# A change to a kernel

A Trainium2 kernel in Tile. Each change is traced through the code before it is run; then its result is given, and at the end why.

## The inputs

From the reference program:

~~~python
kernel_name = 'mk_conv_attn_hybrid_d4_conv_nhwc96_1f976d'
~~~

The reference program's inputs, by name, type and shape:

~~~text
x: float32 [4, 64, 64, 96]
L0_conv_in_proj_w: float32 [384, 96]
L0_conv_conv_w: float32 [192, 1, 3, 3]
L0_conv_conv_b: float32 [192]
L0_conv_x_proj_weight: float32 [4, 38, 192]
L0_conv_dt_projs_weight: float32 [4, 192, 6]
L0_conv_dt_projs_bias: float32 [4, 192]
L0_conv_A_logs: float32 [768, 16]
L0_conv_Ds: float32 [768]
L0_conv_out_norm_w: float32 [192]
L0_conv_out_norm_b: float32 [192]
L0_conv_out_proj_w: float32 [96, 192]
L1_conv_in_proj_w: float32 [768, 192]
L1_conv_conv_w: float32 [384, 1, 3, 3]
L1_conv_conv_b: float32 [384]
L1_conv_x_proj_w: float32 [4, 44, 384]
L1_conv_dt_w: float32 [4, 384, 12]
L1_conv_dt_b: float32 [4, 384]
L1_conv_A_logs: float32 [1536, 16]
L1_conv_Ds: float32 [1536]
L1_conv_out_norm_w: float32 [384]
L1_conv_out_norm_b: float32 [384]
L1_conv_out_proj_w: float32 [192, 384]
L2_attn_Wqkv: float32 [96, 288]
L2_attn_bqkv: float32 [288]
L2_attn_Wff: float32 [96, 96]
L2_attn_bff: float32 [96]
L2_ffn_W1: float32 [384, 96]
L2_ffn_b1: float32 [384]
L2_ffn_W2: float32 [96, 384]
L2_ffn_b2: float32 [96]
L3_attn_Wqkv: float32 [96, 288]
L3_attn_bqkv: float32 [288]
L3_attn_Wff: float32 [96, 96]
L3_attn_bff: float32 [96]
L3_ffn_W1: float32 [384, 96]
L3_ffn_b1: float32 [384]
L3_ffn_W2: float32 [96, 384]
L3_ffn_b2: float32 [96]
~~~

## The kernel

This version passes the check below. Parts that the changes do not touch are left out, as marked.

~~~python
from contextlib import ExitStack
import concourse.bass as bass
import concourse.tile as tile
from concourse import mybir
F32 = mybir.dt.float32
F16 = mybir.dt.float16
F8 = mybir.dt.float8e5
AF = mybir.ActivationFunctionType
ALU = mybir.AluOpType
AX = mybir.AxisListType
PSUM = bass.MemoryType.PSUM
DRAM = bass.MemoryType.DRAM
ET = mybir.EngineType
IN_ORDER = {ET.PE, ET.DVE, ET.Activation, ET.Pool}
NB, HH, WW, CH = 4, 64, 64, 96
LTOK = HH * WW
WF = WW // 2 + 1
NST = 16
C, P = 3, 128
SM = 512
LATE, BURST = "late", "burst"
RATES = [0.67, 1.37, 2.22, 1.62, 1.62, 1.62]
EXP_LN = "natural_log_exp_and_others"
class Cfg:
    def __init__(self, pre, NI, KI, NR, nat, R, parts, rows, segs, eps):
        self.pre = pre
        self.NI, self.PI, self.KI = NI, P // NI, KI
        self.DI = C * self.PI
        self.NR, self.L, self.nat = NR, NR * 64, nat
        self.R, self.M = R, R + 2 * NST
        self.parts = parts
        self.rows = [(sum(rows[:i]), n) for i, n in enumerate(rows)]
        self.segs = [(sum(segs[:i]), n) for i, n in enumerate(segs)]
        self.eps = eps
CFG0 = Cfg("l0", 2, 1, HH, 0, 6, [(0, 32), (32, 64)], [8] * 8, [512] * 8, 1e-5)
CFG1 = Cfg("l1", 1, 2, WF, 1, 12, [(0, WF)], [8, 8, 6, 6, 5], [512, 512, 384, 384, 320], 1e-5)
def spread(flat, n, inner):
    return flat.rearrange("p (r i) -> p i r", i=inner)
class Env:
    def __init__(self, tc, psum):
        self.tc, self.nc, self.psum = tc, tc.nc, psum
        self.later, self.task, self.wants = [], None, None
    def defer(self, fn):
        self.later.append(fn)
    def pool(self, name):
        return self.tc.tile_pool(name=name, bufs=1, reuse_waits="tile")
    def start(self, task):
        self.finish()
        self.task, self.wants = task, None
    def step(self, kind):
        later, self.later = self.later, []
        for fn in later:
            fn()
        if self.task is None or self.wants not in (None, kind):
            return False
        try:
            self.wants = next(self.task)
        except StopIteration:
            assert not self.later
            self.task = None
        return True
    def finish(self):
        while self.task is not None:
            self.step(self.wants)
class Block:
    def __init__(self, tc, pool, cfg, w, ident, dram):
        self.tc, self.nc, self.cfg, self.dram, self.w = tc, tc.nc, cfg, dram, w
        self.ident = ident
        nc = tc.nc
        def load(name, shape, src=None):
            t = pool.tile(list(shape), F32, name=f"{cfg.pre}_{name}", tag=f"{cfg.pre}{name}")
            nc.sync.dma_start(out=t, in_=w[name] if src is None else src)
            return t
        self.xpw = load("xpw", (P, C, 4, cfg.NI * cfg.M))
        self.dtw = load("dtw", (cfg.NI * cfg.M, 4, C * P))
        self.dtb = load("dtb", (P, C, 4))
        self.conv_b = load("conv_b", (P, C))
        self.lnw = load("lnw", (P, C))
        self.lnb = load("lnb", (P, C))
        self.mean_w = load("mean_w", (P, P))
        self.A = load("alog", (P, C, 4, NST))
        nc.scalar.activation(self.A, self.A, AF.Exp)
        nc.vector.tensor_scalar(self.A, self.A, -1.0, None, ALU.mult)
        self.eps = pool.tile([P, 1], F32, name=cfg.pre + "_eps", tag=cfg.pre + "eps")
        nc.vector.memset(self.eps, cfg.eps)
        self.skip = pool.tile([P, C, P], F32, name=cfg.pre + "_skip", tag=cfg.pre + "skip")
        self.diag = dram.tile([P, C, 9, P], F32, name=cfg.pre + "_diagd", tag=cfg.pre + "diagd")
        with tc.tile_pool(name=cfg.pre + "ini", bufs=1) as ip:
            ds = ip.tile([P, C, 4], F32, name=cfg.pre + "_ds", tag="ds")
            nc.sync.dma_start(out=ds, in_=w["ds"])
            dsum = ip.tile([P, C], F32, name=cfg.pre + "_dsum", tag="dsum")
            nc.vector.tensor_reduce(dsum, ds, AX.X, ALU.add)
            convw = ip.tile([P, C, 9], F32, name=cfg.pre + "_convw", tag="convw")
            nc.sync.dma_start(out=convw, in_=w["conv_w"])
            for c in range(C):
                nc.vector.tensor_scalar(self.skip[:, c, :], ident, dsum[:, c : c + 1], None, ALU.mult)
                diag = ip.tile([P, 9, P], F32, name=f"{cfg.pre}_diag{c}", tag="diag", bufs=2)
                for t in range(9):
                    nc.vector.tensor_scalar(diag[:, t, :], ident, convw[:, c, t : t + 1], None, ALU.mult)
                nc.sync.dma_start(out=self.diag[:, c], in_=diag)
    def dram_tile(self, name, shape, g, bufs=2):
        pre = self.cfg.pre
        return self.dram.tile(list(shape), F32, name=f"{pre}_{name}_{g}", tag=f"{pre}{name}", bufs=bufs)
    def in_proj(self, out, wi, half, xin, n):
        cfg = self.cfg
        for i in range(cfg.NI):
            for ki in range(cfg.KI):
                self.nc.tensor.matmul(
                    out[i * cfg.PI : (i + 1) * cfg.PI, :n],
                    wi[:, ki, half, :],
                    xin[:, max(i, ki), :n],
                    start=(ki == 0),
                    stop=(ki == cfg.KI - 1),
                )
    def project(self, E, g, xf, out):
        nc, tc, cfg = self.nc, self.tc, self.cfg
        L, NR = cfg.L, cfg.NR
        u = [self.dram_tile(f"u{j}", (P, C, L), g) for j in range(2)]
        gz = self.dram_tile("gz", (P, C, L), g)
        out.update(u=u, gz=gz)
        PR = max(b - a for a, b in cfg.parts)
        with E.pool(f"{cfg.pre}pj{g}") as sp:
            for c in range(C):
                diag = sp.tile([P, 9, P], F32, name=f"{cfg.pre}_dg_{g}_{c}", tag="diag")
                nc.sync.dma_start(out=diag, in_=self.diag[:, c])
                wi = sp.tile([CH, cfg.KI, 2, cfg.PI], F32, name=f"{cfg.pre}_wi_{g}_{c}", tag="wi", bufs=2)
                nc.sync.dma_start(out=wi, in_=self.w["inw"][:, :, :, c, :])
                for p0, p1 in cfg.parts:
                    nm = f"{cfg.pre}_{g}_{c}_{p0}"
                    pr = p1 - p0
                    def load(r, n, what):
                        x = sp.tile([CH, 2, 512], F32, name=f"xi{what}_{nm}_{r}", tag="xin", bufs=2)
                        nc.sync.dma_start(out=x[:, :, : n * 64], in_=xf[:, :, r * 64 : (r + n) * 64])
                        return x
                    def visits(blocks, half, done):
                        nxt = load(*blocks[0], half)
                        for b, (r, n) in enumerate(blocks):
                            x, nxt = nxt, load(*blocks[b + 1], half) if b + 1 < len(blocks) else None
                            pi = E.psum(f"pi{half}_{nm}_{r}")
                            self.in_proj(pi, wi, half, x, n * 64)
                            E.defer(lambda r=r, n=n, pi=pi: done(r, n, pi))
                            yield
                    pad = sp.tile([P, PR + 2, 66], F32, name=f"pad_{nm}", tag="pad")
                    nc.gpsimd.memset(pad[:, : pr + 2, 0:1], 0.0)
                    nc.gpsimd.memset(pad[:, : pr + 2, 65:66], 0.0)
                    if p0 == 0:
                        nc.gpsimd.memset(pad[:, 0, :], 0.0)
                    if p1 == NR:
                        nc.gpsimd.memset(pad[:, pr + 1, :], 0.0)
                    def to_pad(r, n, pi):
                        nc.scalar.copy(
                            pad[:, r - p0 + 1 : r - p0 + 1 + n, 1:65],
                            pi[:, : n * 64].rearrange("p (r w) -> p r w", w=64),
                        )
                    lo, hi = max(p0 - 1, 0), min(p1 + 1, NR)
                    blocks = [(r, min(8, hi - r)) for r in range(lo, hi, 8)]
                    if blocks[-1][1] < 4 and len(blocks) > 1:
                        cut = hi - lo
                        k = len(blocks)
# ... lines 160 to 162 left out
                    uh = sp.tile([P, PR * 64], F32, name=f"uh_{nm}", tag="h", bufs=2)
                    def to_u(r, n, pc):
                        nc.scalar.activation(
                            uh[:, (r - p0) * 64 : (r - p0 + n) * 64], pc[:, : n * 64], AF.Identity,
                            bias=self.conv_b[:, c : c + 1],
                        )
# ... lines 169 to 190 left out
                    ut = sp.tile([P, 64, PR], F32, name=f"ut_{nm}", tag="h", bufs=2)
                    for w in range(0, 64, 8):
                        yield LATE
                        nc.gpsimd.tensor_copy(
                            ut[:, w : w + 8, :pr],
                            uh[:, : pr * 64].rearrange("p (r w) -> p w r", w=64)[:, w : w + 8, :],
# ... lines 197 to 201 left out
                    zh = sp.tile([P, PR * 64], F32, name=f"zh_{nm}", tag="h", bufs=2)
                    def to_z(r, n, pz):
                        nc.scalar.copy(zh[:, (r - p0) * 64 : (r - p0 + n) * 64], pz[:, : n * 64])
                    yield from visits([(r, n) for r, n in cfg.rows if p0 <= r < p1], 1, to_z)
                    yield BURST
# ... lines 207 to 210 left out
    def gated(self, E, g, io, out_proj):
# ... lines 212 to 214 left out
        with E.pool(f"{cfg.pre}nm{g}") as sp:
            wo = sp.tile([P, C, self.w["wo"].shape[2]], F32, name=f"{cfg.pre}_wo_{g}", tag="wo")
            nc.sync.dma_start(out=wo, in_=self.w["wo"])
            tiles = [
                (b, i, r + i, min(2, n - i)) for b, (r, n) in enumerate(cfg.rows) for i in range(0, n, 2)
            ]
            def load(b, i, r, n):
                nm = f"{cfg.pre}_{g}_{r}"
                yt = sp.tile([P, 2, 2, C * P], F32, name=f"yt_{nm}", tag="yt", bufs=2)
                nc.sync.dma_start(
                    out=yt[: n * 64, 0], in_=yn[:, r * 64 : (r + n) * 64, :].rearrange("k t c -> t k c")
                )
                for m in range(n):
                    nc.sync.dma_start(out=yt[m * 64 : (m + 1) * 64, 1], in_=yo[r + m])
                ut = sp.tile([P, C, P], F32, name=f"ut_{nm}", tag="ut", bufs=2)
                nc.sync.dma_start(out=ut[:, :, : n * 64], in_=u[:, :, r * 64 : (r + n) * 64])
                return yt, ut
# ... lines 232 to 234 left out
            for b, (r, nr) in enumerate(cfg.rows):
                n = nr * 64
                nm = f"{cfg.pre}_{g}_{r}"
                z = sp.tile([P, C, 512], F32, name=f"zb_{nm}", tag="zb")
                nc.sync.dma_start(out=z[:, :, :n], in_=gz[:, :, r * 64 : r * 64 + n])
                y = sp.tile([P, C, 512], F32, name=f"yb_{nm}", tag="yb")
                for i in range(0, nr, 2):
                    m = min(2, nr - i) * 64
                    yt, ut = nxt
                    more = next(todo, None)
                    nxt = load(*more) if more else None
                    ps = E.psum(f"py_{nm}_{i}")[:, : C * P].rearrange("p (c t) -> p c t", c=C)
                    for c in range(C):
# ... lines 248 to 251 left out
                    for c in range(C):
                        for k in range(4):
                            nc.tensor.matmul(
# ... lines 255 to 257 left out
                                start=False,
                                stop=(c == C - 1 and k == 3),
                                is_transpose=True,
                            )
                        if c < C - 1:
                            yield
                    E.defer(lambda i=i, m=m, ps=ps, y=y: nc.scalar.copy(y[:, :, i * 64 : i * 64 + m], ps[:, :, :m]))
                    yield
                pm = E.psum(f"pm_{nm}")
# ... lines 267 to 273 left out
                sq = sp.tile([P, C, 512], F32, name=f"sq_{nm}", tag="sq")
# ... lines 275 to 281 left out
                ln = sp.tile([P, 512], F32, name=f"ln_{nm}", tag="ln")
# ... lines 283 to 296 left out
class Phase:
    def __init__(self, blk, g, io, side, rate):
        self.blk, self.g, self.io, self.side, self.rate = blk, g, io, side, rate
class Seg:
    def __init__(self, ph, k, a, S, first, last):
        self.ph, self.blk, self.cfg = ph, ph.blk, ph.blk.cfg
        self.k, self.a, self.S, self.first, self.last = k, a, S, first, last
        self.rev = k >= 2
        self.nm = f"{self.cfg.pre}_{ph.g}_{k}_{a}"
        self.blocks = [(t, min(P, S - t)) for t in range(0, S, P)]
        full = S // P
        self.runs = [(0, full, P)] + ([(full, full + 1, S % P)] if S % P else [])
        self.bx, self.b, self.c = {}, {}, {}
class Step:
    def __init__(self, z, q, c):
        self.z, self.q, self.c = z, q, c
        self.nm = f"{z.nm}_{q}_{c}"
def scans(tc, ctx, phases, ident):
    nc = tc.nc
    NBK = SM // P
    NQ = NST // 4
    sp = ctx.enter_context(tc.tile_pool(name="scan", bufs=1))
    ps = ctx.enter_context(tc.tile_pool(name="scanps", bufs=1, space=PSUM))
    E = Env(tc, lambda name: ps.tile([P, 512], F32, name=name, tag="ms"))
    segs = []
    for ph in phases:
        for k in (0, 2, 1, 3):
            order = ph.blk.cfg.segs[::-1] if k >= 2 else ph.blk.cfg.segs
            segs += [Seg(ph, k, a, S, i == 0, i == len(order) - 1) for i, (a, S) in enumerate(order)]
    def prepare(z):
        blk, cfg, k, S, nm = z.blk, z.cfg, z.k, z.S, z.nm
        rows = cfg.NI * cfg.M
        def room():
            return ps.tile([P, 512], F32, name=f"pp_{nm}", tag="pp")
        z.u = u = sp.tile([P, C, SM], F32, name=f"us_{nm}", tag="us")
        nc.sync.dma_start(out=u[:, :, :S], in_=z.ph.io["u"][k % 2][:, :, z.a : z.a + S])
        z.xd = blk.dram_tile("xd", (rows, SM), nm, bufs=4)
        yield
        yield
        px = room()
        for c in range(C):
            nc.tensor.matmul(px[:rows, :S], blk.xpw[:, c, k, :], u[:, c, :S], start=(c == 0), stop=(c == C - 1))
        yield
        xs = sp.tile([P, SM], F32, name=f"xs_{nm}", tag="xs", bufs=2)
        nc.scalar.copy(xs[:rows, :S], px[:rows, :S])
        nc.sync.dma_start(out=z.xd[:, :S], in_=xs[:rows, :S])
        yield
        z.delta = sp.tile([P, C, SM], F32, name=f"delta_{nm}", tag="delta", bufs=2)
        for c in range(C):
            pd = room()
            nc.tensor.matmul(pd[:, :S], blk.dtw[:, k, c * P : (c + 1) * P], xs[:rows, :S], start=True, stop=True)
            yield
            nc.scalar.activation(z.delta[:, c, :S], pd[:, :S], AF.Identity, bias=blk.dtb[:, c, k : k + 1])
        yield BURST
        nc.scalar.activation(z.delta[:, :, :S], z.delta[:, :, :S], AF.Softplus)
        nc.scalar.preload_act_table_set(EXP_LN)
        yield
        pb = room()
        pbv = pb[:, : NBK * rows].rearrange("p (b m) -> p b m", b=NBK)
        for i, (t, n) in enumerate(z.blocks):
            nc.tensor.transpose(pbv[:n, i, :], xs[:rows, t : t + n], ident[:rows, :rows])
        z.bt = sp.tile([P, NBK, rows], F32, name=f"bt_{nm}", tag=f"bt{cfg.pre}", bufs=2)
        yield
        for lo, hi, n in z.runs:
            nc.scalar.copy(z.bt[:n, lo:hi, :], pbv[:n, lo:hi, :])
        yield
        yield
        z.du = sp.tile([P, C, SM], F32, name=f"du_{nm}", tag="du", bufs=2)
        nc.vector.tensor_tensor(z.du[:, :, :S], z.delta[:, :, :S], u[:, :, :S], ALU.mult)
        yield
        z.dut = sp.tile([P, NBK, C, P], F32, name=f"dut_{nm}", tag="dut", bufs=2)
        for c in range(C):
            pt = room().rearrange("p (b d) -> p b d", b=NBK)
            for i, (t, n) in enumerate(z.blocks):
                nc.tensor.transpose(pt[:n, i, :], z.du[:, c, t : t + n], ident)
            yield
            for lo, hi, n in z.runs:
                nc.scalar.copy(z.dut[:n, lo:hi, c], pt[:n, lo:hi, :])
    def broadcast(z, n, what):
        cfg, S = z.cfg, z.S
        NI, PI = cfg.NI, cfg.PI
        t = sp.tile([P, 2, SM], F32, name=f"bc{what}_{z.nm}_{n}", tag=f"bc{what}", bufs=2 + 2 * what)
        for i in range(NI):
            r = i * cfg.M + cfg.R + what * NST + n
            nc.sync.dma_start(
                out=t[i * PI : (i + 1) * PI, :, :S],
                in_=z.xd[r : r + 2, :S].rearrange("(o n) l -> o n l", o=1).to_broadcast([PI, 2, S]),
            )
        return t
    def fetch(z, q):
        z.c[q] = [broadcast(z, 4 * q + 2 * j, 1) for j in range(2)]
        z.b[q] = broadcast(z, 4 * q + 2, 0)
    def make_bx(z, q):
        NI, PI, M, R = z.cfg.NI, z.cfg.PI, z.cfg.M, z.cfg.R
        for j in range(2):
            t = sp.tile([P, NBK, C, P], F32, name=f"bx_{z.nm}_{q}_{j}", tag="bx", bufs=4)
            z.bx[q, j] = t
            for b, (_, n) in enumerate(z.blocks):
                for i in range(NI):
                    m = i * M + R + 4 * q + j
                    ch = slice(i * PI, (i + 1) * PI)
                    nc.scalar.activation(
                        t[:n, b, :, ch], z.dut[:n, b, :, ch], AF.Copy, scale=z.bt[:n, b, m : m + 1]
                    )
                    yield
    def take(gen, n):
        for _ in range(n):
            next(gen, None)
    def drain(gen):
        for _ in gen:
            pass
    def room(st, j):
        return ps.tile([P, 512], F32, name=f"ab_{st.nm}_{j}", tag="ab", bufs=3)
    def transposed(st, j):
        pb = room(st, j)
        for b, (t, n) in enumerate(st.z.blocks):
            nc.tensor.transpose(pb[:, t : t + n], st.z.bx[st.q, j][:n, b, st.c], ident[:n, :n])
        return pb
    def exp(out, st, n):
        z = st.z
        nc.scalar.activation(
            out, z.delta[:, st.c, : z.S], AF.Exp, scale=z.blk.A[:, st.c, z.k, n : n + 1]
        )
    def front_x(st):
        st.ax = sp.tile([P, 2, SM], F32, name=f"ax_{st.nm}", tag="ax", bufs=2)
        for j in range(2):
            exp(st.ax[:, j, : st.z.S], st, 4 * st.q + j)
    def front_y(st, j):
        st.ay[j] = room(st, 2 + j)
        exp(st.ay[j][:, : st.z.S], st, 4 * st.q + 2 + j)
    def front_b(st):
        S = st.z.S
        st.hy = sp.tile([P, 2, SM], F32, name=f"hy_{st.nm}", tag="hy")
        du = st.z.du[:, st.c : st.c + 1, :S].to_broadcast([P, 2, S])
        nc.gpsimd.tensor_tensor(st.hy[:, :, :S], du, st.z.b[st.q][:, :, :S], ALU.mult)
    def scan(st, h, j, a, b, n):
        z = st.z
        step = -1 if z.rev else 1
        nc.vector.tensor_tensor_scan(
            h[:, j, : z.S][:, ::step],
            a[:, : z.S][:, ::step],
            b[:, : z.S][:, ::step],
            0.0 if z.first else z.state[st.c][:, n : n + 1],
            ALU.mult,
            ALU.add,
        )
    def keep_state(st, h, n0):
        z = st.z
        if not z.last:
            e = 0 if z.rev else z.S - 1
            nc.scalar.copy(
                z.state[st.c][:, n0 : n0 + 2].rearrange("p (j o) -> p j o", o=1), h[:, :, e : e + 1]
            )
    def accumulate(st, hc, n0):
        z = st.z
        for j in range(2):
            blocks = list(enumerate(z.blocks))
            for b, (t, n) in blocks[:: 1 - 2 * j]:
                nc.tensor.matmul(
                    z.acc[st.c][:n, b, :],
                    hc[:, j, t : t + n],
                    ident,
                    start=(n0 + j == 0 and b == 0),
                    stop=(n0 + j == NST - 1 and b == 0),
                    is_transpose=True,
                )
    def open_segment(z, before):
        if z.first:
            z.state = [
                sp.tile([P, NST], F32, name=f"state_{z.nm}_{c}", tag=f"state{c}", bufs=2) for c in range(C)
            ]
        else:
            z.state = before.state
        z.acc = [
            ps.tile([P, 512], F32, name=f"acc_{z.nm}_{c}", tag=f"acc{c}").rearrange("p (b d) -> p b d", b=NBK)
            for c in range(C)
        ]
    def close_chunk(st):
        z, c = st.z, st.c
        y = sp.tile([P, NBK, P], F32, name=f"y_{st.nm}", tag="y", bufs=2)
        for lo, hi, n in z.runs:
            nc.scalar.copy(y[:n, lo:hi], z.acc[c][:n, lo:hi])
            t = z.a + lo * P
            nc.sync.dma_start(
                out=z.ph.io["y"][z.k % 2][z.k // 2, t : t + (hi - lo) * n, c * P : (c + 1) * P].rearrange(
                    "(b p) d -> p b d", p=n
                ),
                in_=y[:n, lo:hi],
            )
    steps = [Step(z, q, c) for z in segs for q in range(NQ) for c in range(C)]
    none = iter(())
    with tc.manual_schedule(engines=IN_ORDER):
        drain(prepare(segs[0]))
        drain(make_bx(segs[0], 0))
        fetch(segs[0], 0)
        st = steps[0]
        st.px, st.ay = [transposed(st, j) for j in range(2)], {}
        front_x(st)
        front_b(st)
        front_y(st, 0)
        bgen, pgen, pwants, at, due = none, none, None, 0, 0.0
        def prepare_more(kind):
            nonlocal pwants
            if pwants not in (None, kind):
                return False
            pwants = next(pgen, LATE)
            return True
        def slot(kind):
            nonlocal due
            prepare_more(None)
            due = min(due + st.z.ph.rate / 2, 2.0)
            ran = True
            while ran and due >= 1.0:
                ran = E.step(kind)
                due -= ran
        def burst():
            if pwants is BURST:
                return prepare_more(BURST)
            if E.wants is BURST:
                E.step(BURST)
                return True
            return False
        for i, st in enumerate(steps):
            z, q, c, S = st.z, st.q, st.c, st.z.S
            nxt = steps[i + 1] if i + 1 < len(steps) else None
            if q == 0 and c == 0:
                after = segs[at + 1] if at + 1 < len(segs) else None
                if at == 0 or z.ph is not segs[at - 1].ph:
                    z.ph.io["y"] = [z.blk.dram_tile(f"y{j}", (2, z.cfg.L, C * P), z.ph.g) for j in range(2)]
                    E.start(z.ph.side(E))
                open_segment(z, segs[at - 1] if at else None)
                if after and after.ph is not z.ph:
                    E.finish()
                pgen, pwants = prepare(after) if after else none, None
                at += 1
            if c == 0:
                if q + 1 < NQ:
                    bgen = make_bx(z, q + 1)
                    fetch(z, q + 1)
                elif after:
                    drain(pgen)
                    bgen = make_bx(after, 0)
                    fetch(after, 0)
            per = -(-2 * z.cfg.NI * NBK // C)
            hx = sp.tile([P, 2, SM], F32, name=f"hx_{st.nm}", tag="hx")
            scan(st, hx, 0, st.ax[:, 0], st.px[0], 4 * q)
            front_y(st, 1)
            if nxt:
                nxt.ay = {}
                front_x(nxt)
            long = burst()
            scan(st, hx, 1, st.ax[:, 1], st.px[1], 4 * q + 1)
            keep_state(st, hx, 4 * q)
            if nxt:
                if c == C - 1:
                    drain(bgen)
                nxt.px = [transposed(nxt, 0)]
            hcx = sp.tile([P, 2, SM], F32, name=f"hcx_{st.nm}", tag="hcx")
            nc.gpsimd.tensor_tensor(hcx[:, :, :S], hx[:, :, :S], z.c[q][0][:, :, :S], ALU.mult)
            first = 0 if long else per - per // 2
            take(bgen, first)
            scan(st, st.hy, 0, st.ay[0], st.hy[:, 0], 4 * q + 2)
            if nxt:
                nxt.px.append(transposed(nxt, 1))
            slot(None)
            scan(st, st.hy, 1, st.ay[1], st.hy[:, 1], 4 * q + 3)
            keep_state(st, st.hy, 4 * q + 2)
            if nxt:
                front_y(nxt, 0)
            take(bgen, per - first)
            accumulate(st, hcx, 4 * q)
            slot(LATE)
            hcy = sp.tile([P, 2, SM], F32, name=f"hcy_{st.nm}", tag="hcy")
            nc.vector.tensor_tensor(hcy[:, :, :S], st.hy[:, :, :S], z.c[q][1][:, :, :S], ALU.mult)
            if nxt:
                front_b(nxt)
            accumulate(st, hcy, 4 * q + 2)
            if q == NQ - 1:
                close_chunk(st)
        E.finish()
def normalized(E, ins, grp, eps, g, images, out, dram):
    nc = E.nc
    xn = dram.tile([CH, len(images), LTOK], F32, name=f"xn_{g}", tag="xn", bufs=2)
    out["xf"] = xn
    with E.pool(f"gn{g}") as sp:
        for i, b in enumerate(images):
            st = sp.tile([CH, 8, 6], F32, name=f"gst_{b}", tag="gst", bufs=2)
            for q in range(8):
                x = sp.tile([CH, 512], F32, name=f"gx_{b}_{q}", tag="gx", bufs=3)
                nc.sync.dma_start(out=x, in_=ins["xT"][b, :, q * 512 : (q + 1) * 512])
                yield
                nc.vector.bn_stats(st[:, q, :], x)
            mv = sp.tile([CH, 2], F32, name=f"gmv_{b}", tag="gmv", bufs=2)
            nc.vector.bn_aggr(mv, st.rearrange("p a b -> p (a b)"))
            yield
            pg = E.psum(f"pg_{b}")
            nc.tensor.matmul(pg[:CH, 0:1], grp, mv[:, 0:1], start=True, stop=True)
            yield
            gm = sp.tile([CH, 2], F32, name=f"gm_{b}", tag="gm", bufs=2)
            nc.vector.tensor_copy(gm[:, 0:1], pg[:CH, 0:1])
            dv = sp.tile([CH, 1], F32, name=f"gdv_{b}", tag="gdv", bufs=2)
            nc.vector.tensor_tensor(dv, mv[:, 0:1], gm[:, 0:1], ALU.subtract)
            nc.vector.scalar_tensor_tensor(dv, dv, dv, mv[:, 1:2], ALU.mult, ALU.add)
            yield
            pv = E.psum(f"pgv_{b}")
            nc.tensor.matmul(pv[:CH, 0:1], grp, dv, start=True, stop=True)
            yield
            nc.scalar.activation(gm[:, 1:2], pv[:CH, 0:1], AF.Ln, bias=eps[:CH])
            nc.scalar.activation(gm[:, 1:2], gm[:, 1:2], AF.Exp, scale=-0.5)
            yield
            for q in range(8):
                x = sp.tile([CH, 512], F32, name=f"gy_{b}_{q}", tag="gx", bufs=3)
                nc.sync.dma_start(out=x, in_=ins["xT"][b, :, q * 512 : (q + 1) * 512])
                yield LATE
                nc.vector.tensor_scalar(x, x, gm[:, 0:1], gm[:, 1:2], ALU.subtract, ALU.mult)
                nc.sync.dma_start(out=xn[:, i, q * 512 : (q + 1) * 512], in_=x)
        yield
def out0(images, ins, x0):
    def task(E, blk, sp, wo, y, r, nr):
        nc = E.nc
        PI = blk.cfg.PI
        tok = slice(r * 64, (r + nr) * 64)
        for i, b in enumerate(images):
            xr = sp.tile([P, 4, CH], F32, name=f"xr_{b}_{r}", tag="xr", bufs=2)
            nc.sync.dma_start(out=xr, in_=ins["x"][b, tok, :].rearrange("(t p) c -> p t c", p=P))
            po = E.psum(f"po_{b}_{r}")[:, : 4 * CH].rearrange("p (t c) -> p t c", t=4)
            half = slice(i * PI, (i + 1) * PI)
            for m in range(4):
                for c in range(C):
                    nc.tensor.matmul(
                        po[:, m, :],
                        y[half, c, m * P : (m + 1) * P],
                        wo[half, c, :],
                        start=(c == 0),
                        stop=(c == C - 1),
                    )
            yield
            nc.vector.tensor_tensor(xr, xr, po, ALU.add)
            nc.sync.dma_start(out=x0[b][tok, :].rearrange("(t p) c -> p t c", p=P), in_=xr)
    return task
def out1(att, b):
    def task(E, blk, sp, wo, y, r, nr):
        nc = E.nc
        a = sp.tile([HH, 8, 2 * CH], F32, name=f"ab_{b}_{r}", tag="ab")
        for i0 in range(0, nr, 2):
            m = min(2, nr - i0)
            po = E.psum(f"po1_{b}_{r}_{i0}")[:HH, : 4 * CH].rearrange("p (k c) -> p k c", k=2)
            for i in range(m):
                for c in range(C):
                    nc.tensor.matmul(
                        po[:, i, :],
                        y[:, c, (i0 + i) * HH : (i0 + i + 1) * HH],
                        wo[:, c, :],
                        start=(c == 0),
                        stop=(c == C - 1),
                    )
            E.defer(lambda i0=i0, m=m, po=po: nc.scalar.copy(a[:, i0 : i0 + m, :], po[:, :m, :]))
            yield
        nc.sync.dma_start(out=att[:, r : r + nr, :], in_=a[:, :nr, :])
    return task
def fourier(E, cst, x, b, dram, out):
    nc = E.nc
    xf = dram.tile([CH, 2, WF * HH], F32, name=f"xf_{b}", tag="xf", bufs=2)
    out["xf"] = xf
    G = 12
    with E.pool(f"ff{b}") as sp:
        fw = sp.tile([WW, 2 * WF], F32, name=f"fw_{b}", tag="fw")
        nc.sync.dma_start(out=fw, in_=cst["fw"])
        fh = sp.tile([HH, 2, 2 * HH], F32, name=f"fh_{b}", tag="fh")
        nc.sync.dma_start(out=fh, in_=cst["fh"])
        z = sp.tile([HH, 2 * WF, CH], F32, name=f"z_{b}", tag="z")
        def load(c0):
            t = sp.tile([WW, HH, G], F32, name=f"xw_{b}_{c0}", tag="xw", bufs=2)
            nc.sync.dma_start(out=t, in_=x.rearrange("(h w) c -> w h c", w=WW)[:, :, c0 : c0 + G])
            return t
        nxt = load(0)
        yield
        yield
        for c0 in range(0, CH, G):
            xw, nxt = nxt, load(c0 + G) if c0 + G < CH else None
            for i0 in range(0, G, 6):
                pz = E.psum(f"pfz_{b}_{c0}_{i0}")[:HH, : 12 * WF].rearrange("p (c k) -> p c k", c=6)
                for i in range(6):
                    nc.tensor.matmul(pz[:, i, :], xw[:, :, i0 + i], fw, start=True, stop=True)
                c1 = c0 + i0
                E.defer(
                    lambda c1=c1, pz=pz: nc.scalar.copy(z[:, :, c1 : c1 + 6], pz.rearrange("p c k -> p k c"))
                )
                yield
        for k0 in range(0, WF, 4):
            nk = min(4, WF - k0)
            px = E.psum(f"pfx_{b}_{k0}").rearrange("p (k r h) -> p k r h", k=4, r=2)
            for i in range(nk):
                o = px[:CH, i, :, :].rearrange("p r h -> p (r h)")
                nc.tensor.matmul(o, z[:, k0 + i, :], fh[:, 0, :], start=True, stop=False)
                nc.tensor.matmul(o, z[:, WF + k0 + i, :], fh[:, 1, :], start=False, stop=True)
            def put(k0=k0, nk=nk, px=px):
                xo = sp.tile([CH, 2, 4, HH], F32, name=f"xo_{b}_{k0}", tag="xo", bufs=2)
                nc.scalar.copy(xo[:, :, :nk, :], px[:CH, :nk].rearrange("p k r h -> p r k h"))
                nc.sync.dma_start(
                    out=xf[:, :, k0 * HH : (k0 + nk) * HH], in_=xo[:, :, :nk, :].rearrange("p r k h -> p r (k h)")
                )
# ... lines 699 to 701 left out
def inverse(E, cst, att, x, b, x1):
    nc = E.nc
    G = 32
    with E.pool(f"fi{b}") as sp:
        ih = sp.tile([HH, 2, 2 * HH], F32, name=f"ih_{b}", tag="ih")
        nc.sync.dma_start(out=ih, in_=cst["ih"])
        iw = sp.tile([WF, 2, WW], F32, name=f"iw_{b}", tag="iw")
        nc.sync.dma_start(out=iw, in_=cst["iw"])
        for c0 in range(0, CH, G):
            a = sp.tile([HH, WF, 2, G], F32, name=f"at_{b}_{c0}", tag="at")
# ... lines 712 to 715 left out
            v = sp.tile([WF, G, 2, HH], F32, name=f"v_{b}_{c0}", tag="v")
            for i0 in range(0, G, 4):
                pv = E.psum(f"piv_{b}_{c0}_{i0}").rearrange("p (c r h) -> p c r h", c=4, r=2)
                for i in range(4):
                    o = pv[:WF, i, :, :].rearrange("p r h -> p (r h)")
                    nc.tensor.matmul(o, a[:, :, 0, i0 + i], ih[:, 0, :], start=True, stop=False)
                    nc.tensor.matmul(o, a[:, :, 1, i0 + i], ih[:, 1, :], start=False, stop=True)
                E.defer(lambda i0=i0, pv=pv, v=v: nc.scalar.copy(v[:, i0 : i0 + 4], pv[:WF]))
                yield
            HC = 16
            for h0 in range(0, HH, HC):
                xr = sp.tile([WW, HC, G], F32, name=f"xr1_{b}_{c0}_{h0}", tag="xr", bufs=2)
# ... lines 728 to 742 left out
NT = LTOK // P
def tokens(E, ins, consts, ident, x1, b, out):
    nc = E.nc
    A = CH + 1
    with E.pool(f"tk{b}") as sp:
        eps = sp.tile([P, 1], F32, name=f"tk_eps_{b}", tag="eps")
        nc.vector.memset(eps, 1e-5)
        mask = sp.tile([CH, CH], F32, name=f"tk_mask_{b}", tag="mask")
        nc.sync.dma_start(out=mask, in_=consts["head_mask"])
        x = sp.tile([P, NT, CH], F32, name=f"tok_{b}", tag="tok")
        nc.sync.dma_start(out=x, in_=x1.rearrange("(p t) c -> p t c", t=NT))
        xn = sp.tile([P, NT, A], F32, name=f"xn_{b}", tag="xn")
        nc.gpsimd.memset(xn[:, :, CH:A], 1.0)
        yield
        yield
        def layer_norm(nm):
            Q = 8
            parts = []
            def scale(part, ts):
                t0, v = part
                for t in ts:
                    nc.scalar.activation(xn[:, t0 + t, :CH], xn[:, t0 + t, :CH], AF.Copy, scale=v[:, t : t + 1])
            n = NT // Q
            for i in range(n + 2):
# ... lines 767 to 769 left out
                if i < n:
                    t0 = i * Q
                    s = sp.tile([P, 2, Q], F32, name=f"lns_{nm}_{t0}", tag="lns", bufs=3)
# ... lines 773 to 785 left out
                if i < n:
                    sq = sp.tile([P, Q, CH], F32, name=f"lnq_{nm}_{t0}", tag="lnq", bufs=2)
# ... lines 788 to 793 left out
        def small(rows, lhs, rhs, name, into):
            pw = E.psum(name)[:rows, : rhs.shape[1]]
            nc.tensor.matmul(pw, lhs, rhs, start=True, stop=True)
            E.defer(lambda: into(pw))
        for ly in (2, 3):
            nm = f"{b}_{ly}"
            wq = sp.tile([A, 3 * CH], F32, name=f"wqkv_{nm}", tag="wqkv")
            nc.sync.dma_start(out=wq, in_=ins[f"l{ly}_wqkv"])
            wqt = sp.tile([CH, A], F32, name=f"wqt_{nm}", tag="wqt")
            nc.sync.dma_start(out=wqt, in_=ins[f"l{ly}_wqt"])
            wff = sp.tile([CH, CH], F32, name=f"wff_{nm}", tag="wff")
            nc.sync.dma_start(out=wff, in_=ins[f"l{ly}_wff"])
            bff = sp.tile([A, CH], F32, name=f"bff_{nm}", tag="bff")
            nc.sync.dma_start(out=bff, in_=ins[f"l{ly}_bff"])
            q = {}
            for name, shape in (("w1", [CH, 4 * CH]), ("w2", [P, 3, CH]), ("b1", [P, 3]), ("b2", [P, CH])):
                t = sp.tile(shape, F32, name=f"{name}_{nm}", tag=name)
                src = ins[f"l{ly}_{name}"]
                nc.sync.dma_start(out=t, in_=src.to_broadcast([P, CH]) if name == "b2" else src)
                q[name] = sp.tile(shape, F8, name=f"q{name}_{nm}", tag=f"q{name}")
                yield LATE
# ... lines 815 to 824 left out
            gs = sp.tile([A, A], F32, name=f"gs_{nm}", tag="gs")
            nc.scalar.copy(gs, pg)
            yield
            gv = sp.tile([A, CH], F32, name=f"gv_{nm}", tag="gv")
            small(A, gs, wq[:, 2 * CH : 3 * CH], f"pgv_{nm}", lambda t: nc.scalar.copy(gv, t))
            yield
            mt = sp.tile([CH, CH], F32, name=f"mt_{nm}", tag="mt")
            small(CH, gv, wq[:, CH : 2 * CH], f"pm_{nm}", lambda t: nc.vector.tensor_tensor(mt, t, mask, ALU.mult))
            yield
            pw = sp.tile([CH, CH], F32, name=f"pws_{nm}", tag="pws")
            small(CH, mt, wff, f"pw_{nm}", lambda t: nc.scalar.copy(pw, t))
            yield
            wo = sp.tile([A, CH], F32, name=f"wo_{nm}", tag="wo")
            small(A, wqt, pw, f"pe_{nm}", lambda t: nc.vector.tensor_tensor(wo, t, bff, ALU.add))
            yield
            for g in range(NT // 4):
# ... lines 841 to 843 left out
                xt = sp.tile([A, 512], F32, name=f"xt_{nm}_{g}", tag="xt", bufs=2)
                E.defer(lambda xt=xt, pt=pt: nc.scalar.copy(xt, pt))
                yield
                po = E.psum(f"pao_{nm}_{g}")[:, : 4 * CH].rearrange("p (t c) -> p t c", t=4)
                for i in range(4):
                    nc.tensor.matmul(po[:, i, :], xt[:, i * P : (i + 1) * P], wo, start=True, stop=True)
                xs = x[:, g * 4 : g * 4 + 4, :]
                E.defer(lambda xs=xs, po=po: nc.vector.tensor_tensor(xs, xs, po, ALU.add))
                yield
            yield from layer_norm(nm + "f")
            for g in range(NT // 4):
# ... lines 855 to 857 left out
                x8 = sp.tile([CH, 512], F8, name=f"x8_{nm}_{g}", tag="x8", bufs=2)
                E.defer(lambda x8=x8, pt=pt: nc.vector.tensor_copy(x8, pt, saturate=False))
                yield
                h16 = sp.tile([P, 3, 512], F16, name=f"h16_{nm}_{g}", tag="h16")
                h8 = sp.tile([P, 3, 512], F8, name=f"h8_{nm}_{g}", tag="h8")
                for j in range(3):
                    ph = E.psum(f"ph_{nm}_{g}_{j}")
                    nc.tensor.matmul(ph, q["w1"][:, j * P : (j + 1) * P], x8, start=True, stop=True)
                    E.defer(lambda j=j, ph=ph, h16=h16: nc.scalar.copy(h16[:, j, :], ph))
                    yield LATE if j == 2 else None
                for j in range(3):
                    nc.vector.tensor_scalar(
# ... lines 870 to 883 left out
                y16 = sp.tile([P, 4, CH], F16, name=f"y16_{nm}_{g}", tag="y16")
                E.defer(lambda y16=y16, po=po: nc.scalar.copy(y16, po))
                yield LATE
                nc.vector.tensor_tensor(
# ... lines 888 to 893 left out
def build(tc, ins, consts, out):
    nc = tc.nc
    with ExitStack() as ctx:
        cp = ctx.enter_context(tc.tile_pool(name="const", bufs=1))
        dram = ctx.enter_context(tc.tile_pool(name="dram", bufs=1, space=DRAM))
        nc.scalar.preload_act_table_set(EXP_LN)
        ident = cp.tile([P, P], F32, name="ident", tag="ident")
        nc.sync.dma_start(out=ident, in_=consts["ident"])
        grp = cp.tile([CH, CH], F32, name="grp", tag="grp")
# ... lines 903 to 907 left out
        x0 = [dram.tile([LTOK, CH], F32, name=f"x0_{b}", tag=f"x0_{b}") for b in range(NB)]
        x1 = [dram.tile([LTOK, CH], F32, name=f"x1_{b}", tag=f"x1_{b}") for b in range(NB)]
        pairs = [dict(images=range(2 * g, 2 * g + 2)) for g in range(2)]
        single = [dict() for _ in range(NB)]
        def begin0(E, g):
            io = pairs[g]
            yield from normalized(E, ins, grp, blk[0].eps, g, io["images"], io, dram)
            yield from blk[0].project(E, g, io["xf"], io)
        def end0(E, g):
            io = pairs[g]
            put = out0(io["images"], ins, x0)
            yield from blk[0].gated(
                E, g, io, lambda E, *a: put(E, blk[0], *a)
            )
            yield
        def begin1(E, b):
            io = single[b]
            yield from fourier(E, consts, x0[b], b, dram, io)
            yield from blk[1].project(E, b, io["xf"], io)
        def end1(E, b):
            io = single[b]
            att = dram.tile([HH, WF, 2 * CH], F32, name=f"att_{b}", tag="att", bufs=2)
            put = out1(att, b)
            yield from blk[1].gated(
                E, b, io, lambda E, *a: put(E, blk[1], *a)
            )
            yield
            yield from inverse(E, consts, att, x0[b], b, x1[b])
            yield from tokens(E, ins, consts, ident, x1[b], b, out)
        def side(*parts):
            def run(E):
                for fn, i in parts:
                    yield from fn(E, i)
            return run
        def alone(task):
            with tc.tile_pool(name="aloneps", bufs=4, space=PSUM) as ps:
                E = Env(tc, lambda name: ps.tile([P, 512], F32, name=name, tag="ps"))
                E.start(task(E))
                E.finish()
        alone(side((begin0, 0)))
        with ExitStack() as inner:
            scans(
                tc,
                inner,
                [
                    Phase(blk[0], 0, pairs[0], side((begin0, 1)), RATES[0]),
                    Phase(blk[0], 1, pairs[1], side((end0, 0), (begin1, 0), (begin1, 1)), RATES[1]),
                    Phase(blk[1], 0, single[0], side((end0, 1), (begin1, 2), (begin1, 3)), RATES[2]),
                    Phase(blk[1], 1, single[1], side((end1, 0)), RATES[3]),
                    Phase(blk[1], 2, single[2], side((end1, 1)), RATES[4]),
                    Phase(blk[1], 3, single[3], side((end1, 2)), RATES[5]),
                ],
                ident,
# ... lines 961 to 982 left out
def _block_inputs(np, cfg, g):
    NI, PI, M, R = cfg.NI, cfg.PI, cfg.M, cfg.R
    def chan(v):
        v = v.reshape((C, PI) + v.shape[1:])
        v = v.transpose((1, 0) + tuple(range(2, v.ndim)))
        return np.concatenate([v] * NI)
    def dirs(v):
        v = v.reshape((4, cfg.DI) + v.shape[1:])
        return chan(v.transpose((1, 0) + tuple(range(2, v.ndim))))
# ... lines 992 to 1020 left out
def kernel(**inputs):
# ... lines 1022 to 1048 left out
    for into, group in ((ins, data), (consts, _constants(np))):
        for name, v in group.items():
            v = np.ascontiguousarray(v)
            arrays[f"in_{name}"] = v
            into[name] = nc.dram_tensor(
                f"in_{name}", v.shape, mybir.dt.from_np(v.dtype), kind="ExternalInput"
            ).ap()
    out = nc.dram_tensor("out_0", (NB, LTOK, CH), F32, kind="ExternalOutput").ap()
# ... lines 1057 to 1061 left out
~~~

## The check

Each version is built for the chip and then run in the instruction-level simulator with its race detector on. The run must end, and the outputs must be finite and agree with the reference within bounds. A version can fail by a data race, a semaphore race, a deadlock, NaN or inf, wrong values, a read of memory that it has not written, or a refusal by the build. The simulator fills memory that was never written with NaN and refuses most reads of bytes that still belong to an earlier tile. Tile gives a tile its slot at its first write; tiles of one tag take their slots in the order in which the code first writes them, while other ready work may be reordered; a deadlock over slots is found when the kernel is built.

## Change 1, to the kernel above

~~~diff
--- before.py
+++ after.py
@@ -444,7 +444,7 @@
         z = st.z
         if not z.last:
             e = 0 if z.rev else z.S - 1
-            nc.scalar.copy(
+            nc.gpsimd.tensor_copy(
                 z.state[st.c][:, n0 : n0 + 2].rearrange("p (j o) -> p j o", o=1), h[:, :, e : e + 1]
             )
     def accumulate(st, hc, n0):
@@ -494,6 +494,7 @@
         front_x(st)
         front_b(st)
         front_y(st, 0)
+        closing = None
         bgen, pgen, pwants, at, due = none, none, None, 0, 0.0
         def prepare_more(kind):
             nonlocal pwants
@@ -503,12 +504,9 @@
             return True
         def slot(kind):
             nonlocal due
-            prepare_more(None)
-            due = min(due + st.z.ph.rate / 2, 2.0)
-            ran = True
-            while ran and due >= 1.0:
-                ran = E.step(kind)
-                due -= ran
+            due = min(due + st.z.ph.rate / 3, 3.0)
+            if due >= 1.0:
+                due -= E.step(kind)
         def burst():
             if pwants is BURST:
                 return prepare_more(BURST)
@@ -546,33 +544,38 @@
                 front_x(nxt)
             long = burst()
             scan(st, hx, 1, st.ax[:, 1], st.px[1], 4 * q + 1)
-            keep_state(st, hx, 4 * q)
+            slot(None)
             if nxt:
                 if c == C - 1:
                     drain(bgen)
                 nxt.px = [transposed(nxt, 0)]
             hcx = sp.tile([P, 2, SM], F32, name=f"hcx_{st.nm}", tag="hcx")
             nc.gpsimd.tensor_tensor(hcx[:, :, :S], hx[:, :, :S], z.c[q][0][:, :, :S], ALU.mult)
+            keep_state(st, hx, 4 * q)
             first = 0 if long else per - per // 2
             take(bgen, first)
             scan(st, st.hy, 0, st.ay[0], st.hy[:, 0], 4 * q + 2)
             if nxt:
                 nxt.px.append(transposed(nxt, 1))
+            prepare_more(None)
             slot(None)
             scan(st, st.hy, 1, st.ay[1], st.hy[:, 1], 4 * q + 3)
             keep_state(st, st.hy, 4 * q + 2)
             if nxt:
                 front_y(nxt, 0)
             take(bgen, per - first)
+            if closing:
+                close_chunk(closing)
             accumulate(st, hcx, 4 * q)
+            prepare_more(None)
             slot(LATE)
             hcy = sp.tile([P, 2, SM], F32, name=f"hcy_{st.nm}", tag="hcy")
             nc.vector.tensor_tensor(hcy[:, :, :S], st.hy[:, :, :S], z.c[q][1][:, :, :S], ALU.mult)
             if nxt:
                 front_b(nxt)
             accumulate(st, hcy, 4 * q + 2)
-            if q == NQ - 1:
-                close_chunk(st)
+            closing = st if q == NQ - 1 else None
+        close_chunk(closing)
         E.finish()
 def normalized(E, ins, grp, eps, g, images, out, dram):
     nc = E.nc
~~~

### Trace

1. The diff, hunk by hunk.
- keep_state: the state save moves from `nc.scalar.copy` to `nc.gpsimd.tensor_copy`. It touches `z.state[c]` and tags `hx` and `hy`, all SBUF.
- Before the loop, `closing = None` is new.
- slot: it no longer calls `prepare_more(None)`. The credit is rate/3, capped at 3.0, with at most one `E.step` per call.
- Loop: a third slot follows the second hx scan. `keep_state(st, hx, ...)` moves after the hcx product, and `prepare_more(None)` is written out twice.
- `close_chunk` runs one step later, before `accumulate(st, hcx, ...)`, plus once after the loop. It touches PSUM tags acc0..acc2, tag `y` and the DRAM tiles `io["y"]`.

2. The Pool copy. Operands are `state[:, n0:n0+2]` viewed as [P,2,1] and `h[:, :, e:e+1]`, both fp32 SBUF tiles. The Trainium skill's PSUM page forbids GpSimd only PSUM operands, and neither operand is in PSUM. The Pool copy reads all 128 partitions of a tile written by VectorE and feeds a VectorE scan, so each hand-over is cross-engine and Tile adds the wait. Legal and ordered.

3. Can Pool order close a cycle with `hx` or `hy`, each with one buffer? The scan's own Pool work in a step is, in order: hcx product, save hx, save hy, `front_b(nxt)`.
- Save hx needs the two hx scans, which precede it in DVE order.
- Save hy needs the second hy scan, which waits on nothing from Pool later than `front_b` of the previous step.
- `front_b(nxt)` writes the new `hy` after the hcy product, which DVE issues without needing that new tile.

Each wait points backwards in code order. No cycle.

4. State contents. At q=0 columns 0,1 come from hx and 2,3 from hy; at q=3 columns 12..15. The next segment's scan at (q,c) reads the columns that the previous segment saved at the same (q,c), 12 steps earlier. Its own save comes after its scans. `if not z.last` is unchanged, and `z.first` uses 0.0. All reads are of written columns.

5. PSUM accumulators. For segment s, the last steps are (3,0), (3,1), (3,2).
- At (3,1), `close_chunk(closing)` copies acc0.
- At (3,2) it copies acc1.
- At (0,0) of s+1 it copies acc2.

`open_segment` has by then called `tile()` for the new acc tiles, but `close_chunk` goes through `st.z.acc`, the old segment's list. The new acc0 is first written by `accumulate(st, hcx, 4 * q)` at (0,0), after acc0 was closed two steps earlier. The new acc2 is first written at (0,2), after its close at (0,0). PSUM slots are handed over in order, and the final `close_chunk(closing)` covers the very last chunk.

6. prepare: two `prepare_more(None)` calls per step, as many as before. `drain(pgen)` still precedes `make_bx(after, 0)`. `px` is allocated by `transposed(nxt, 0)` after bgen is drained at c=2. Counts hold.

7. The DRAM side: who reads `io["y"]`, and when? At (0,0) of a new phase, the code runs `E.start(z.ph.side(E))`. Phase 1's side begins with `(end0, 0)`, which calls `blk[0].gated` on pairs[0], the `y` that phase 0 wrote. With the old code the c=2 chunk closed at the end of the previous step, before this start. It is now issued after the scans of (0,0). Does the side task run before it?

8. The credit at that moment. At (0,0) of phase 0's last segment, `if after and after.ph is not z.ph: E.finish()` empties the side task, so `self.task` is None. `E.step` then returns False and `due -= False` subtracts nothing. That segment has 12 steps of three slots, each adding 0.67/3 = 0.223: 36 × 0.223 = 8.04, so `due` reaches the cap of 3.0. At (0,0) of phase 1, `slot(None)` after the second hx scan gives min(3.0 + 0.457, 3.0) = 3.0, hence one E.step. `E.wants` is None after start, so the step is taken, leaving 2.0. The `slot(None)` after the first hy scan gives 2.457 and a second E.step. Both precede `if closing: close_chunk(closing)`.

9. What those two steps emit. `gated` loads `wo` and defines `load`; lines 232 to 234 are left out. The printed code after them uses `next(todo, None)` and `yt, ut = nxt`, so those three lines must set up both `todo` and `nxt`. The first loop trip then loads `z` and calls `nxt = load(*more)` before its first matmuls. Even if one hidden line is a yield, the first trip falls in the second step. So the first yt loads (r=0, n=2) are issued before the pending close: `yo[r + m]` for m=0 and 1, with both k planes and all 384 channels, as the shape `yt[..., 1]` = [64, 2, C*P] shows.

10. What is still unwritten then. The last segment of phase 0 has k=3, whose order is `segs[::-1]`, ending at a=0, S=512. Its c=2 chunk goes to `io["y"][1][1, 0:512, 256:384]`. The view `yo` is defined in lines 212 to 214, left out. Whether row 0 is tokens 0..63 or the tokens at stride 64, it includes tokens in 0..511. Channels 256..383 of plane 1 at those tokens have no writer before this read in code order. Tile derives dependencies from access order, so the later write becomes a write after the read. No wait can bring the data earlier. Those bytes were never written.

11. Is it the first fault? Phase 0's own side is `begin0`, which reads no `y`, so nothing earlier meets this. The same pattern recurs at later phase starts (end0 1, end1 0, and so on). The first case comes earlier. Chunks c=0 and c=1 are closed before the new phase, so only c=2 is exposed.

12. Weighing. The Pool copy, the accumulator hand-over and the prepare order close. The delayed `close_chunk` across the phase boundary does not: the side task, with full credit, reads the last chunk of `y` before its store is issued, on every schedule. It is not a race, since Tile orders that store behind the read. The forecast is a read of never-written DRAM, with NaN as the form it could otherwise take.

Verdict before the run: it reads memory that it has not written, or goes out of bounds (chance of passing: 5 in 100).

### Result

The version produced NaN or inf.

~~~text
NonfiniteError: l0_y1_0_1200 has 1024 nan elements, 2.083333333333333%
~~~

## Trying a fix

Steps 7 to 10 found it. In `l0_y1_0_1200`, 1024 NaN are 2.083333333333333% of 49152 = 64 × 2 × 384, one `yo` row read; 1024 = 8 tokens × 128 channels, the late c=2 chunk if rows step by 64 tokens. Close it before the phase start.

~~~diff
--- before.py
+++ after.py
@@ -521,4 +521,7 @@
                 after = segs[at + 1] if at + 1 < len(segs) else None
                 if at == 0 or z.ph is not segs[at - 1].ph:
+                    if closing:
+                        close_chunk(closing)
+                        closing = None
                     z.ph.io["y"] = [z.blk.dram_tile(f"y{j}", (2, z.cfg.L, C * P), z.ph.g) for j in range(2)]
                     E.start(z.ph.side(E))
~~~

At a phase start the last chunk is now stored in code before `E.start`, so Tile makes every `yo` and `yn` load wait for it. All phase starts pass this line. Clearing `closing` prevents a second close; within a phase the delay stays. The copy needs only accumulations issued one step earlier, so no new slot cycle appears. What remains is a second fault in phases 1 to 5, which the NaN stopped from showing. Chance of passing: 90 in 100.

The patched version passed the check.

The run confirms the repair in the simulator; the patched version was not run on a chip. The patch cures the fault and gives up only the one-step delay of the c=2 chunk at phase starts. Tying the 8 tokens to a stride of 64 guessed at lines 212 to 214. "every `yo` and `yn` load" is too wide: this k=3 chunk goes to `io["y"][1]`, and in `blk[0]` `yn` is likely `io["y"][0]`. "only accumulations issued one step earlier" holds for the last ones; those of q=0 to 2 came earlier.

## Why change 1 failed

The rule comes from the code and Tile's dependency tracking: dependencies follow code order, so a store issued after a load of the same bytes is ordered behind it, and no wait can bring its data forward. Before the change, `if q == NQ - 1: close_chunk(st)` ended the same step, so the store preceded `E.start`. A chip would be harmed too: the load takes whatever HBM held there (not run).

The trace in hindsight. Steps 7 to 10 decided it, and they hold. Step 12 put a never-written read first and NaN as "the form it could otherwise take"; the message reports the NaN. Step 9 inferred `todo` and `nxt` from lines 232 to 234, and step 10 left open which tokens a row of `yo` holds, lines 212 to 214 being left out. The count in the message makes a stride of 64 likely, since 64 contiguous tokens would give 8192 NaN. The later cases of step 11 were not seen in a run: the failing run ended earlier, and the patched version closes the chunk at every phase start.

To carry over. When a store is put off to the next loop step, check what that next step starts before it reaches the store, above all at a phase boundary where a side task reads the same DRAM tile.
